# A change to a kernel

A Trainium2 kernel in raw Bass. Each change is traced through the code before it is run; then its result is given, and at the end why.

## The kernel

This version passes the check below. Parts that the changes do not touch are left out, as marked.

~~~python
import math
from contextlib import ExitStack, contextmanager
import numpy as np
import concourse.bass as bass
from concourse import mybir
F32 = mybir.dt.float32
F32R = mybir.dt.float32r
I32 = mybir.dt.int32
U32 = mybir.dt.uint32
ALU = mybir.AluOpType
ACT = mybir.ActivationFunctionType
AX = mybir.AxisListType
P = 128
HI, LO = 0, 1
# ... lines 15 to 17 left out
class Turn:
    def __init__(self, at, reg=None):
        self.at, self.reg = at, reg
    def count(self, per, more):
        if self.reg is None:
            return self.at * per + more
        return self.reg * per + (self.at * per + more)
    def before(self):
        return Turn(self.at - 1, self.reg)
# ... lines 27 to 34 left out
    def sem(name):
        used.append(nc.alloc_semaphore(name=f"{phase}_{name}"))
        return used[-1]
# ... lines 38 to 40 left out
class Fills:
# ... lines 42 to 56 left out
    def before(self, turn, kinds=None):
# ... lines 58 to 67 left out
    def until(self, turn, fill, kinds=None):
        flat = self.flat(self.which(turn))
        n = flat.index(fill) + 1
        return self.before(turn, kinds) + sum(kinds is None or f[0] in kinds for f in flat[:n])
# ... lines 72 to 78 left out
def window_attention(nc, B, T, x, Wq, bq, Wk, bk, Wv, bv, Wo, bo, x1, h2T, blanks, rest, next_weights, ctx, ctxs,
                     ctxn, craw, ctxT, space, first):
    C = x.shape[2]
    KC = C // P
# ... lines 83 to 86 left out
    WIN, D = 64, 32
    HEADS = C // D
    R0, R1 = WIN, T - WIN
    QT, KT = WIN // 2 + R1, WIN // 2 + WIN
    TB = 4
    TURNS = B // TB
# ... lines 93 to 95 left out
    HEAD = [[("N", s) for s in range(TB)] + KQ]
    FULL = [
# ... lines 98 to 102 left out
    FIRST = [[f for f in fs if not (f[0] == "A" and s < 1 or f[0] == "O" and s < 2 or f[0] == "M" and s < 3)]
             for s, fs in enumerate(FULL)]
    LAST = [[f for f in fs if f[0] not in "NKQ"] for fs in FULL]
    TAIL = [[("O", 0), ("A", 0), ("M", 0)], [("O", 1), ("M", 1)], [("M", 2)]]
    fills = Fills(HEAD, FIRST, FULL, LAST, TAIL, TURNS, 4)
# ... lines 108 to 110 left out
    HALVED = "KQVWANM"
    def back(turn, s, n):
        return (turn, s - n) if s >= n else (turn.before(), s - n + TB)
    with ExitStack() as stack:
        def sb(name, shape, dt=F32):
            return stack.enter_context(nc.sbuf_tensor(f"w_{name}", shape, dt))
        sem = stack.enter_context(semaphores(nc, "w"))
        first, _ = first
        ends = [space]
# ... lines 120 to 135 left out
        bqs, bks, bvs = sb("bqs", [P, KC]), sb("bks", [P, 1]), sb("bvs", [P, 1])
        bos = sb("bos", [T, C])
        ident = sb("ident", [P, P])
# ... lines 139 to 146 left out
        probs = sb("probs", [P, 2, HEADS // 2, WIN])
# ... lines 148 to 162 left out
        ps_t = [bank(f"ps_t{u}") for u in range(2)]
        ps_f = [bank(f"ps_f{n}") for n in range(4)]
        w_in = [sem(f"w_in{n}") for n in range(4)]
        w_hi, w_lo, b_in = sem("w_hi"), sem("w_lo"), sem("b_in")
        ident_done, power_ready, zeroed = sem("ident"), sem("power"), sem("zeroed")
# ... lines 168 to 172 left out
        st1_ready, mv1_ready, rs1_ready, h1_ready = sem("st1"), sem("mv1"), sem("rs1"), sem("h1")
        st2_ready, mv2_ready, rs2_ready, h2_ready = sem("st2"), sem("mv2"), sem("rs2"), sem("h2")
        ve1_ready, ve2_ready, pw1_ready, pw2_ready = sem("ve1"), sem("ve2"), sem("pw1"), sem("pw2")
        scores_ready, top_ready, less_ready, exp_ready = sem("scores"), sem("top"), sem("less"), sem("exp")
        total_ready, inv_ready, normed = sem("total"), sem("inv"), sem("normed")
        probsT_ready, p_raw, pT_lo = sem("probsT"), sem("p_raw"), sem("pT_lo")
        biased = sem("biased")
        fill_ready, fill_hi, fill_done = sem("fill_ready"), sem("fill_hi"), sem("fill_done")
        ctx_padded, ctx_in, ctx_ready, ctx_raw, ctx_lo = (sem("ctx_padded"), sem("ctx_in"), sem("ctx_ready"),
                                                          sem("ctx_raw"), sem("ctx_lo"))
        ctx_out = [sem(f"ctx_out{n}") for n in range(2)]
        EARLY = ["wk", "xT"] + [f"wq{c}" for c in range(KC)] + ["wv"]
        early_in = {name: sem(f"early_{name}") for name in EARLY}
# ... lines 186 to 188 left out
        for w, dst in ((Wq, wq), (Wo, wo)):
            for n in range(2):
                stages.append(([(w[n * half * P:(n + 1) * half * P, :].rearrange("(c p) n -> p c n", p=P), None)],
                               [dst[:, a, n * half:(n + 1) * half, :] for a in (HI, LO)], half))
        kv = 2 * D
        kv_src = [(w.rearrange("(c p) n -> p c n", p=P), (j, e)) for j, w in enumerate((Wk, Wv)) for e in range(2)]
# ... lines 195 to 203 left out
        def early_part(name):
# ... lines 205 to 208 left out
            if name == "xT":
                src = h2T[:, :, 0:TB * T].rearrange("c p t -> p c t")
            else:
                src = (Wk2 if name == "wk" else Wv2)[:, 0:C].rearrange("(c p) d -> p c d", p=P)
            return [first[n][:, a] for n, a in PARTS[name]], src
        with nc.Block() as block:
            loop = TURNS - 2
            @block.sync
            def _(sp):
# ... lines 218 to 259 left out
                def load_w(n, what):
                    if what == "kv":
                        for src, (j, e) in kv_src:
                            at = staged(n, 2 * KC)[:, j * KC:(j + 1) * KC, e * kv:(e + 1) * kv]
                            sp.dma_start(at, src).then_inc(w_in[n % ROOMS], 16)
# ... lines 265 to 271 left out
                for e in range(2):
                    sp.dma_start(bks[e * kv:(e + 1) * kv, :], bk.rearrange("(p a) -> p a", a=1)).then_inc(b_in, 16)
                    sp.dma_start(bvs[e * kv:(e + 1) * kv, :], bv.rearrange("(p a) -> p a", a=1)).then_inc(b_in, 16)
                sp.dma_start(bos[:], bo.rearrange("(a n) -> a n", a=1).to_broadcast([T, C])).then_inc(b_in, 16)
                for n, what in enumerate(plan[ROOMS:], ROOMS):
                    sp.wait_ge(w_lo, n - ROOMS + 1)
                    load_w(n, what)
                def store_x1(turn, s, at, f):
                    n = turn.count(TB, s)
                    n = sp.snap(n) if turn.reg is not None else n
                    sp.wait_ge(fill_done, fills.until(at, f))
                    sp.nop(nofuse=True)
                    sp.dma_start(x1[bass.ds(n, 1)].rearrange("a t c -> (a t) c"), xr[:, s, :]).then_inc(x1_out[s], 16)
                def store_h2(turn, s, at, f):
                    t = turn.count(TB * T, (s - 1) * T)
                    t = sp.snap(t) if turn.reg is not None else t
                    sp.wait_ge(fill_done, fills.until(at, f))
# ... lines 289 to 297 left out
                def load_early(names):
                    for name in names:
                        (_, _, raw), src = early_part(name)
                        sp.dma_start(raw, src).then_inc(early_in[name], 16)
                def turn_of(turn, last=False):
                    for s, fs in enumerate(fills.lists[fills.which(turn)]):
                        if last and s == 1:
                            sp.wait_ge(fill_ready, fills.until(turn, ("V", 0)))
                            sp.wait_ge(h1_ready, TB * TURNS)
                            sp.wait_ge(w_lo, len(plan))
# ... lines 308 to 344 left out
            def _(pool):
                make_identity(pool, ident[:], ident_done)
                pool.wait_ge(power_ready, 1)
                def factors(turn, s, mv, rs, nb, mv_ready, ve_ready, pw_ready, rs_ready):
# ... lines 349 to 351 left out
                    pool.tensor_scalar(rs[:, par, :], mv[:, par, 1:2], EPS, None, ALU.add).then_inc(ve_ready, 1)
# ... lines 353 to 363 left out
                def add_bias(turn, s):
                    pool.wait_ge(xr_in[s], turn.count(16, 16))
                    pool.nop(nofuse=True)
                    pool.tensor_tensor(xr[:, s, :], xr[:, s, :], bos[:], ALU.add).then_inc(biased, 1)
                def low_ctx(turn, s):
                    pool.wait_ge(ctx_raw, turn.count(TB, s + 1))
                    pool.nop(nofuse=True)
                    hi, lo = (ctxT[:, s % 2, a].rearrange("p c s -> p (c s)") for a in (HI, LO))
                    pool.tensor_tensor(lo, craw, hi.bitcast(F32), ALU.subtract).then_inc(ctx_lo, 1)
                def low_probs(turn, s):
                    for u in range(2):
                        pool.wait_ge(p_raw, turn.count(8, 2 * s + u + 1))
                        pool.nop(nofuse=True)
                        pool.tensor_tensor(pT[:, LO, 4 * u:4 * u + 4, :], praw[:, 4 * u:4 * u + 4, :],
                                           pT[:, HI, 4 * u:4 * u + 4, :].bitcast(F32), ALU.subtract).then_inc(pT_lo, 1)
# ... lines 379 to 418 left out
            def twice(a, stride):
                parts, batches, columns = a.ap
                return bass.AP(tensor=a.tensor, offset=a.offset, ap=[parts, batches, [stride, 2], columns])
            def places(f, b):
                kind, n = f
                if kind == "K":
                    src = b[:, 0:TB * KT].rearrange("p (b t) -> p b t", b=TB)
                    return [(src[D * j:D * (j + 1), :, 32 * w:32 * w + WIN],
                             *[kd[D * j:D * (j + 1), a, :, w, WIN * j:WIN * (j + 1)] for a in (HI, LO)],
                             bks[D * j:D * (j + 1), :]) for w in range(2) for j in range(4)]
                if kind == "Q":
                    src = b[:, 0:TB * QT].rearrange("p (b t) -> p b t", b=TB)
                    return [(src[:, :, 0:R0], *[qa[:, a, n, :, 0:R0] for a in (HI, LO)], bqs[:, n:n + 1]),
                            (src[:, :, WIN // 2:QT], *[qb[:, a, n, :, R0:T] for a in (HI, LO)], bqs[:, n:n + 1])]
                if kind == "W":
                    src = b[:, 0:TB * WIN].rearrange("p (b t) -> p b t", b=TB)
                    return [(twice(src[WIN * g:WIN * (g + 1), :, D * g:D * (g + 1)], 0),
                             *[twice(vd[WIN * g:WIN * (g + 1), a, :, n, 0, D * g:D * (g + 1)], P + WIN)
                               for a in (HI, LO)], None) for g in range(2)]
                src = b[:, 0:KC * T].rearrange("p (c t) -> p c t", c=KC)
                if kind == "N":
                    return [(src, *[hT[:, a, :, n, :] for a in (HI, LO)], None)]
                if kind == "A":
                    par = (n - 1) % 2
                    return [(src, *[oT[:, par, a] for a in (HI, LO)], None)]
                batch = (n - 3) % TB
                return [(src, hs[:, batch // 2, :, (batch % 2) * T:(batch % 2 + 1) * T], None, None)]
            @block.scalar
            def _(act):
                def both_windows(b, j):
                    w0 = b[D * j:D * (j + 1), 0:TB * KT].rearrange("p (b t) -> p b t", b=TB)[:, :, 0:WIN]
                    parts, batches, keys = w0.ap
                    return bass.AP(tensor=w0.tensor, offset=w0.offset, ap=[parts, batches, [WIN // 2, 2], keys])
                def fill(turn, f):
                    b = ps_f[fills.bank(turn, f)]
                    act.wait_ge(fill_ready, fills.until(turn, f))
                    if f[0] == "V":
                        src = b[0:WIN, 0:TB * KT].rearrange("p (b t) -> p b t", b=TB)[:, :, 0:WIN]
                        act.activation(vt[:, 0], twice(src, 0), ACT.Identity, bias=bvs[0:WIN, :]).then_inc(fill_hi, 1)
                        return
                    if f[0] == "M" and f[1] % 2 and not (turn.reg is None and turn.at == 0):
                        act.wait_ge(h2_out[((f[1] - 3) % TB) // 2], turn.count(16, 0) if f[1] == 3 else turn.count(16, -16))
                    if f[0] == "K":
                        for j in range(4):
                            last = act.activation(kd[D * j:D * (j + 1), HI, :, :, WIN * j:WIN * (j + 1)], both_windows(b, j),
                                                  ACT.Identity, bias=bks[D * j:D * (j + 1), :])
                        last.then_inc(fill_hi, 1)
                        return
                    for src, hi, lo, bias in places(f, b):
                        if bias is None:
                            last = act.activation(hi, src, ACT.Copy)
                        else:
                            last = act.activation(hi, src, ACT.Identity, bias=bias)
                    last.then_inc(fill_hi, 1)
                def probsT(turn, s):
                    for u in range(2):
                        act.wait_ge(probsT_ready, turn.count(8, 2 * s + u + 1))
                        rows = ps_t[u][:, 0:4 * T].rearrange("p (c t) -> p c t", c=4)
                        act.activation(pT[:, HI, 4 * u:4 * u + 4, :], rows, ACT.Copy)
                        if not (turn.reg is None and turn.at == 0 and s == 0):
                            act.wait_ge(pT_lo, turn.count(8, 2 * s + u - 1))
                        act.activation(praw[:, 4 * u:4 * u + 4, :], rows, ACT.Copy).then_inc(p_raw, 1)
# ... lines 481 to 491 left out
                def exps(turn, s):
                    for u in range(2):
                        act.wait_ge(less_ready, turn.count(8, 2 * s + u + 1))
                        act.activation(probs[0:T, u], probs[0:T, u], ACT.Exp, scale=SCALE).then_inc(exp_ready, 1)
# ... lines 496 to 542 left out
                def split(n, what):
                    arrivals = sum(len(kv_src) if plan[m] == "kv" else 1 for m in range(n % ROOMS, n + 1, ROOMS))
                    act.wait_ge(w_in[n % ROOMS], 16 * arrivals)
                    if what == "kv":
                        act.activation(wk[:, HI], staged(n, 2 * KC)[:, 0:KC], ACT.Copy)
                        act.activation(wv[:, HI], staged(n, 2 * KC)[:, KC:2 * KC], ACT.Copy).then_inc(w_hi, 1)
                    else:
                        act.activation(what[1][HI], staged(n, half), ACT.Copy).then_inc(w_hi, 1)
                def high_early(names):
                    for name in names:
                        (hi, _, raw), _ = early_part(name)
                        act.wait_ge(early_in[name], 16)
                        act.activation(hi, raw, ACT.Copy).then_inc(early_hi, 1)
# ... lines 556 to 578 left out
            def _(dve):
# ... lines 580 to 585 left out
                def split(n, what):
                    dve.wait_ge(w_hi, n + 1)
                    if what == "kv":
                        dve.tensor_tensor(wk[:, LO], staged(n, 2 * KC)[:, 0:KC], wk[:, HI].bitcast(F32), ALU.subtract)
                        dve.tensor_tensor(wv[:, LO], staged(n, 2 * KC)[:, KC:2 * KC], wv[:, HI].bitcast(F32),
                                          ALU.subtract).then_inc(w_lo, 1)
                    else:
                        dve.tensor_tensor(what[1][LO], staged(n, half), what[1][HI].bitcast(F32), ALU.subtract) \
                            .then_inc(w_lo, 1)
# ... lines 595 to 599 left out
                def stats1(turn, s):
                    dve.wait_ge(xa_in[s], turn.count(16, 16))
                    if not (turn.reg is None and turn.at == 0 and s < 2):
                        dve.wait_ge(h1_ready, turn.count(TB, s - 1))
                    stats(turn, s, xa, st1, mv1, st1_ready, mv1_ready)
                def fill(turn, f):
                    b = ps_f[fills.bank(turn, f)]
                    dve.wait_ge(fill_hi, fills.until(turn, f, HALVED))
                    if f[0] == "M":
                        dve.wait_ge(fill_done, fills.until(turn, f) - 1)
                        dve.nop(nofuse=True)
                        dve.memset(mark[:], 0.0).then_inc(fill_done, 1)
                        return
                    if f[0] == "V":
                        src = b[0:WIN, 0:TB * KT].rearrange("p (b t) -> p b t", b=TB)[:, :, WIN // 2:WIN // 2 + WIN]
                        dve.tensor_scalar(vt[:, 1], twice(src, 0), bvs[0:WIN, :], None, ALU.add).then_inc(fill_done, 1)
                        return
                    for src, hi, lo, bias in places(f, b):
                        if bias is None:
                            last = dve.tensor_tensor(lo, src, hi.bitcast(F32), ALU.subtract)
                        else:
                            last = dve.scalar_tensor_tensor(out=lo, in0=src, scalar=bias, in1=hi.bitcast(F32),
                                                            op0=ALU.add, op1=ALU.subtract)
                    last.then_inc(fill_done, 1)
                def less_top(turn, s):
                    for u in range(2):
                        n = turn.count(8, 2 * s + u + 1)
                        scores = ps_s[u][0:T, :].rearrange("p (h k) -> p h k", k=WIN)
                        dve.wait_ge(scores_ready, n)
# ... lines 629 to 632 left out
                        dve.tensor_tensor(probs[0:T, u], scores,
                                          top[:, u, :].unsqueeze(2).to_broadcast([T, HEADS // 2, WIN]),
                                          ALU.subtract).then_inc(less_ready, 1)
                def totals(turn, s, u):
                    n = turn.count(8, 2 * s + u + 1)
                    dve.wait_ge(exp_ready, n)
                    dve.tensor_reduce(total[:, u, :], probs[0:T, u], AX.X, ALU.add).then_inc(total_ready, 1)
                    dve.wait_ge(total_ready, n)
                    dve.reciprocal(inv[:, u, :], total[:, u, :]).then_inc(inv_ready, 1)
                def residual(at, f, turn, s):
                    dve.wait_ge(fill_ready, fills.until(at, f))
                    dve.wait_ge(biased, turn.count(TB, s + 1))
                    dve.tensor_tensor(xr[:, s, :], ps_f[fills.bank(at, f)][0:T, :], xr[:, s, :], ALU.add) \
                        .then_inc(fill_done, 1)
                    dve.wait_ge(fill_done, fills.until(at, f))
# ... lines 648 to 673 left out
                def low_early(names):
                    for name in names:
                        (hi, lo, raw), _ = early_part(name)
                        dve.wait_ge(early_hi, EARLY.index(name) + 1)
                        dve.tensor_tensor(lo, raw, hi.bitcast(F32), ALU.subtract).then_inc(early_lo, 1)
# ... lines 679 to 688 left out
                dve.wait_ge(w_lo, len(plan))
# ... lines 690 to 698 left out
            def _(pe):
# ... lines 700 to 704 left out
                def fill(turn, f):
                    kind, n = f
                    k = fills.free(turn, f)
                    if not (isinstance(k, int) and k == 0):
                        pe.wait_ge(fill_done, k)
# ... lines 710 to 719 left out
                    elif kind in "KV":
                        w = wk if kind == "K" else wv
                        if kind == "K":
                            pe.wait_ge(fill_done, fills.until(turn, ("N", TB - 1)))
# ... lines 724 to 729 left out
                    elif kind == "W":
                        pe.wait_ge(fill_done, fills.until(turn, ("V", 0)))
# ... lines 732 to 735 left out
                    elif kind == "A":
                        at, s = back(turn, n, 1)
                        pe.wait_ge(pT_lo, at.count(8, 2 * s + 2))
                        if s == 0:
                            pe.wait_ge(fill_done, fills.until(at, ("W", 1)))
# ... lines 741 to 746 left out
                    else:
                        at, s = back(turn, n, 2)
                        a_turn, a_step = (at, s + 1) if s + 1 < TB else (Turn(at.at + 1, at.reg), 0)
                        pe.wait_ge(fill_done, fills.until(a_turn, ("A", a_step)))
                        if turn.reg is None and (turn.at, n) == (0, 2):
                            pe.wait_ge(w_lo, len(plan))
# ... lines 753 to 755 left out
                def scores(turn, s):
                    if s == 0:
                        pe.wait_ge(fill_done, fills.until(turn.before(), ("Q", KC - 1)))
# ... lines 759 to 815 left out
    KC = C // P
    shapes = {"wq": [P, 2, KC, 2 * C], "xT": [P, 2, KC, 4 * T], "wk": [P, 2, CC, C], "wv": [P, 2, CC, C]}
    tensors, at = {}, space
# ... lines 819 to 824 left out
def cross_attention(nc, B, T, S, h2T, ctxs, ctxT, space, first, mask, Wq, Wk, Wv, Wo, wg, base, mid, result, room, sums, last_sum, kept, W, W_in, experts):
    D = 128
    C = h2T.shape[0] * P
    KC = C // P
# ... lines 829 to 831 left out
    E = wg.shape[1]
# ... lines 833 to 838 left out
    NKC = len(CHUNKS)
    WIDE = NKC * P
# ... lines 841 to 846 left out
    TILES = B * T // P
# ... lines 848 to 889 left out
    HEAD = [("K", 0, g) for g in range(G)] + [("Q", 0, h) for h in range(H)] + [("V", 0, 0)]
    TAIL = [("L", TILES - 3, 0), ("R", TILES - 2, 0), ("L", TILES - 2, 0), ("R", TILES - 1, 0), ("L", TILES - 1, 0)]
    ORDER = HEAD + [f for i in range(STEPS) for f in early_fills(i) + late_fills(i)] + \
# ... lines 893 to 896 left out
    HALVED = {f: n for n, f in enumerate(f for f in ORDER if f[0] not in "RL")}
    BANKS = 2
    def until(f):
        return PLACE[f] + 1
# ... lines 901 to 905 left out
        at = b * T % RING
# ... lines 907 to 932 left out
    with ExitStack() as stack:
        def sb(name, shape, dt=F32):
            return stack.enter_context(nc.sbuf_tensor(f"x_{name}", shape, dt))
        sem = stack.enter_context(semaphores(nc, "x"))
        first, at = first
        wq, xT, wk, wv = (first[name] for name in ("wq", "xT", "wk", "wv"))
        ends = [at]
        def placed(name, shape, dt=F32):
            ends.append(ends[-1] + 4 * math.prod(shape[1:]))
# ... lines 942 to 947 stand in the diff
        wo_raw = nc.alloc_sbuf_tensor_at("x_wo_raw", [P, H, C], F32, offset=nc.sbuf_base - 4 * H * C)
        UNITS_QX = 2 * KC * (H * D + T4) // C
# ... lines 950 to 954 left out
        kT = sb("kT", [P, 2, G, SE], F32R)
        v = sb("v", [P, 2, VRING, G * D], F32R)
# ... lines 957 to 962 stand in the diff
        bias = sb("bias", [T, 4])
        total = sb("total", [T, 4])
# ... lines 965 to 971 left out
        ps_t = [bank(f"ps_t{h}") for h in range(2)]
# ... lines 973 to 976 left out
        w_hi, w_lo = sem("w_hi"), sem("w_lo")
# ... lines 978 to 985 left out
        fill_ready, fill_hi, fill_done = sem("fill_ready"), sem("fill_hi"), sem("fill_done")
# ... lines 987 to 1025 left out
        with nc.Block() as block:
            @block.sync
            def _(sp):
                def load_experts(units):
                    for u in units:
                        e, o = divmod(u, KC)
                        sp.dma_start(experts[:, u, :], W[e, o * P:(o + 1) * P, :]).then_inc(W_in[e], 16)
# ... lines 1033 to 1039 left out
                def load_ctxT(b):
                    sp.wait_ge(fill_ready, until(("V", b - 2, NKC - 1)))
                    sp.dma_start(ctxT[:, b % 2].rearrange("p a c s -> p (a c s)").bitcast(F32), ctxs[b % B]) \
                        .then_inc(ctxT_in[b % 2], 16)
                def load_x(quad):
                    sp.wait_ge(fill_ready, until(("Q", quad - 1, H - 1)))
# ... lines 1046 to 1048 left out
                def load_base(tile):
# ... lines 1050 to 1053 left out
                    if TILES + 2 <= tile < HALVES * TILES - 1:
                        sp.wait_ge(kept[tile % 2], 16 * ((tile - TILES) // 2))
                    sp.dma_start(sum_of(tile)[:, 0:C], tile_rows(base if tile < TILES else mid, tile)) \
                        .then_inc(base_in[tile % 2], 16)
                def store(tile):
# ... lines 1059 to 1061 left out
                    else:
                        t = tile - TILES
                        sp.wait_ge(gate_ready, t + 1)
                        sp.dma_start(result[t * P:(t + 1) * P, :], sum_of(tile)).then_inc(kept[tile % 2], 16)
# ... lines 1066 to 1069 left out
                for b in range(NB):
# ... lines 1071 to 1074 left out
                    if b == B - 4:
                        sp.wait_ge(fill_ready, until(("Q", B // QUAD - 1, H - 1)))
# ... lines 1077 to 1080 left out
                    if b == B - 1:
                        sp.wait_ge(fill_ready, until(("V", B - 1, NKC - 1)))
# ... lines 1083 to 1094 left out
                    if b == B - 2:
                        for n in range(PIECES["k"]):
                            sp.wait_ge(fill_ready, until(("K", B - 1, n)))
# ... lines 1098 to 1140 left out
            def _(act):
                def split(piece):
                    kind, half, n = piece
                    hi, lo = weight(piece)
# ... lines 1145 to 1153 left out
                def fill(f):
# ... lines 1155 to 1161 left out
                    src, dst = source(f, ps_f[bank_of(f)])
# ... lines 1163 to 1214 left out
            def _(dve):
# ... lines 1216 to 1219 left out
                def split(piece):
                    hi, lo = weight(piece)
# ... lines 1222 to 1253 left out
                def fill(f):
# ... lines 1255 to 1259 left out
                    src, dst = source(f, ps_f[bank_of(f)])
                    dve.wait_ge(fill_hi, halved(f))
                    dve.tensor_tensor(dst[LO], src, dst[HI].bitcast(F32), ALU.subtract).then_inc(fill_done, 1)
                def add(tile):
# ... lines 1264 to 1278 left out
                def maxima(i):
                    for h in range(2):
# ... lines 1281 to 1286 left out
                        dve.tensor_tensor_reduce(out=probs[0:T, m, 0:SE], in0=ps_s[h][0:T, 0:SE], in1=mrow[i // G % 2][:],
                                                 scale=1.0, scalar=-3.0e38, op0=ALU.add, op1=ALU.max,
# ... lines 1289 to 1356 left out
            def _(pe):
                pe.wait_ge(ident_done, 2)
                seen = [0]
                def weights(kind, half, piece=None):
# ... lines 1361 to 1363 left out
                    if seen[0] < n:
                        pe.wait_ge(w_lo, n)
# ... lines 1366 to 1370 left out
                def fill(f):
                    kind, at, n = f
                    if PLACE[f] >= BANKS:
# ... lines 1374 to 1378 left out
                        else:
                            pe.wait_ge(fill_done, halved(held))
# ... lines 1381 to 1425 left out
                def scores(i):
                    b, g = divmod(i, G)
                    pe.wait_ge(fill_done, halved(("K", b, g)))
                    t = b % QUAD * T
                    for h in range(2):
                        n = 2 * i + h
                        if b % QUAD == 0:
                            pe.wait_ge(fill_done, halved(("Q", b // QUAD, 2 * g + h)))
# ... lines 1434 to 1437 left out
                def probsT(i):
                    for h in range(2):
                        n = 2 * i + h
                        pe.wait_ge(normed, n + 1)
# ... lines 1442 to 1449 stand in the diff
                    if g == 0:
                        pe.wait_ge(fill_done, halved(("V", b, NKC - 1)))
# ... lines 1452 to 1454 left out
                    product(ps_o[:, 0:T2], [(v[0:rows, a, v_slot(b, c), g * D:(g + 1) * D], pT[0:rows, b_, c, :])
                                            for c, (_, rows) in enumerate(CHUNKS) for a, b_ in PASSES]).then_inc(pv_ready, 1)
# ... lines 1457 to 1486 left out
def expert_ffn(nc, B, T, C, x2r, kept, logits, space, experts, W_in, W, b, out):
# ... lines 1488 to 1490 left out
    KC = C // P
    E = W.shape[0]
    TILES = N // P
    SLOTS = TILES + E - 1
# ... lines 1495 to 1502 stand in the diff
        def bank(name):
            return stack.enter_context(nc.psum_tensor(f"m_{name}", [P, 512], F32))
        sem = stack.enter_context(semaphores(nc, "m", kept + W_in))
        wT = [sb("wT_hi", [P, E, KC, KC, P], F32R),
              nc.alloc_sbuf_tensor_at("m_wT_lo", [P, E, KC, KC, P], F32R, offset=space)]
        bias = sb("bias", [P, E, C])
        rows = sb("rows", [P, U, R])
        h = sb("h", [P, 2, C])
# ... lines 1511 to 1516 stand in the diff
        before = sb("before", [P, E, TILES])
        summed = sb("summed", [P, E, TILES])
        resets = sb("resets", [P, E, TILES])
        like = sb("like", [P, TILES, E])
        places = sb("places", [P, TILES, E])
# ... lines 1522 to 1529 left out
        ends = sb("ends", [P, SLOTS, E])
# ... lines 1531 to 1538 left out
        at_lane = y[:].rearrange("p a c -> p (a c)").bitcast(BF16)[:, 0:TILES * P].rearrange("p (t s) -> p t s", t=TILES)
        found = y[:].rearrange("p a c -> p (a c)")[:, TILES * P // 2:TILES * P // 2 + 3 * SLOTS] \
            .rearrange("p (a k) -> p a k", a=3)
        at_tile = h[:].rearrange("p a c -> p (a c)").bitcast(BF16)[:, 0:TILES * 2 * SLOTS] \
            .rearrange("p (t a k) -> p t a k", t=TILES, a=2)
        assert TILES * P // 2 + 3 * SLOTS <= Y * C and TILES * 2 * SLOTS <= 4 * C
        ps_t = [bank(f"t{n}") for n in range(2)]
        ps_y = [bank(f"y{n}") for n in range(2)]
        ps_r = [bank(f"r{n}") for n in range(2)]
        ps_i = bank("i")
        ps_w = ps_t + ps_y
# ... lines 1550 to 1556 stand in the diff
        rows_in = [sem(f"rows_in{n}") for n in range(U)]
        out_done = [sem(f"out_done{n}") for n in range(Y)]
        h_ready, rT_ready, rT_hi, rT_lo = sem("h_ready"), sem("rT_ready"), sem("rT_hi"), sem("rT_lo")
        y_ps, y_biased, y_ready = sem("y_ps"), sem("y_biased"), sem("y_ready")
        def transposed(u, a):
            e, o = divmod(u, KC)
            return wT[a][:, e, o]
        def w_bank(u):
            return ps_w[u % 4][:].rearrange("p (c t) -> p c t", c=KC)
        with nc.Block() as block:
            @block.sync
            def _(sp):
                sp.dma_start(experts[:, UNITS - 1, :], W[E - 1, C - P:C, :]).then_inc(W_in[E - 1], 16)
# ... lines 1570 to 1573 left out
            def _(pool):
# ... lines 1575 to 1586 left out
                pool.iota(kinds[:], pattern=[[1, SLOTS]], base=0, channel_multiplier=0,
# ... lines 1588 to 1592 left out
                pool.iota(spare[:], pattern=[[0, (SLOTS + Y - 1) // Y], [P, Y]], base=N + P, channel_multiplier=1,
                          allow_small_or_imprecise_dtypes=True).then_inc(iota_done, 1)
                pool.iota(steps[:].rearrange("p t e -> p (t e)"), pattern=[[1, SLOTS], [0, E]], base=0,
                          channel_multiplier=0, allow_small_or_imprecise_dtypes=True).then_inc(iota_done, 1)
                def gather(k):
# ... lines 1598 to 1614 stand in the diff
                    pool.indirect_dma_start(out=out, out_offset=bass.IndirectOffsetOnAxis(ap=index[:, k:k + 1], axis=0),
                                            in_=y[:, k % Y, :], in_offset=None).then_inc(out_done[k % Y], 16)
                    if k + U < SLOTS:
                        gather(k + U)
                for n in range(Y):
# ... lines 1620 to 1630 stand in the diff
                        act.wait_ge(y_ps, k - 1)
                    act.activation(rT[:, k % 2, HI], ps_t[k % 2][:].rearrange("p (c t) -> p c t", c=KC), ACT.Copy) \
                        .then_inc(rT_hi, 1)
            @block.vector
            def _(dve):
# ... lines 1636 to 1644 left out
                def low_w(u):
                    dve.wait_ge(w_hi, u + 1)
                    dve.tensor_tensor(transposed(u, LO), w_bank(u), transposed(u, HI).bitcast(F32), ALU.subtract) \
                        .then_inc(w_lo, 1)
# ... lines 1649 to 1654 left out
                dve.tensor_tensor(chosen[:], places[:], over_e(best[:]), ALU.is_equal).then_inc(chosen_ready, 1)
# ... lines 1656 to 1663 left out
                tiles = number[:, 0].rearrange("p a e -> p (a e)")
# ... lines 1665 to 1690 left out
                for t in range(TILES):
                    dve.tensor_scalar(at_lane[:, t, :], lane[:], in_tile[:, t:t + 1], None, ALU.is_equal) \
                        .then_inc(lanes_ready, 1)
                dve.wait_ge(iota_done, 7)
                link(dve.tensor_tensor(ends[:], steps[:], over_t(past, SLOTS), ALU.is_ge))
                link(dve.tensor_reduce(ownerf[:], ends[:], AX.X, ALU.add))
                link(dve.tensor_scalar(ownerf[:], ownerf[:], float(E - 1), None, ALU.min))
                dve.tensor_copy(owner[:], ownerf[:]).then_inc(owner_ready, 1)
                dve.wait_ge(inverted, 1)
                a, b_ = ps_i[:, 0:SLOTS], ps_i[:, SLOTS:2 * SLOTS]
                dve.scalar_tensor_tensor(out=found[:, 0, :], in0=a, scalar=0.0, in1=spare[:, 0:SLOTS],
                                         op0=ALU.is_equal, op1=ALU.mult)
                dve.tensor_scalar(found[:, 1, :], a, float(P), -float(P), ALU.mult, ALU.add)
                link(dve.tensor_copy(found[:, 2, :], b_))
# ... lines 1705 to 1711 stand in the diff
                    if k >= 2:
                        dve.wait_ge(rT_ready, k - 1)
                    dve.tensor_scalar(h[:, k % 2, :], rows[:, k % U, 0:C], rows[:, k % U, MEAN:MEAN + 1],
                                      rows[:, k % U, RSTD:RSTD + 1], ALU.subtract, ALU.mult).then_inc(h_ready, 1)
                def copy_rT(k):
                    dve.wait_ge(rT_hi, k + 1)
                    dve.tensor_tensor(rT[:, k % 2, LO], ps_t[k % 2][:].rearrange("p (c t) -> p c t", c=KC),
                                      rT[:, k % 2, HI].bitcast(F32), ALU.subtract).then_inc(rT_lo, 1)
                def finish(k):
# ... lines 1721 to 1728 left out
                    dve.scalar_tensor_tensor(out=y[:, k % Y, :], in0=y[:, k % Y, :], scalar=rows[:, k % U, GATE:GATE + 1],
                                             in1=rows[:, k % U, 0:C], op0=ALU.mult, op1=ALU.add).then_inc(y_ready, 1)
# ... lines 1731 to 1735 left out
                for k in range(SLOTS):
                    if k + 2 < SLOTS:
                        normal(k + 2)
                    if k + 1 < SLOTS:
                        copy_rT(k + 1)
                    finish(k)
            @block.tensor
            def _(pe):
# ... lines 1744 to 1776 stand in the diff
                        last = pe.transpose(ps_t[k % 2][:, c * P:(c + 1) * P], h[:, k % 2, c * P:(c + 1) * P], ident[:])
                    last.then_inc(rT_ready, 1)
                def product(k):
# ... lines 1780 to 1784 left out
                    for m, (a, b_, c) in enumerate(jobs):
# ... lines 1786 to 1795 left out
def decoder_block(nc, x, ctx_1024, mask, attn_Wq, attn_bq, attn_Wk, attn_bk, attn_Wv, attn_bv, attn_Wo, attn_bo,
                  xattn_Wq, xattn_Wk, xattn_Wv, xattn_Wo, ffn_wg, ffn_W, ffn_b, out):
    B, T, C = x.shape
    S = ctx_1024.shape[1]
    E = ffn_W.shape[0]
# ... lines 1801 to 1810 left out
    with nc.sbuf_tensor("room", [P, C + N // P * E + C // P * E], F32) as room, \
            nc.sbuf_tensor("sums", [P, 2, C + 3], F32) as sums, \
            nc.sbuf_tensor("ctxT", [P, 2, 2, CC, SE], F32R) as ctxT:
        ctxn = room[:, 0:-(-S // P) * CC * P].rearrange("p (c d) -> p c d", d=CC * P)
        craw = sums[:].rearrange("p a c -> p (a c)")[:, 0:CC * SE]
        with nc.sbuf_tensor("space", [P, SPACE // 4], F32):
# ... lines 1817 to 1822 left out
            kept = [nc.alloc_semaphore(name=f"kept{n}") for n in range(2)]
            W_in = [nc.alloc_semaphore(name=f"W_in{e}") for e in range(E)]
            experts = nc.alloc_sbuf_tensor_at("experts", [P, C // P * E, C], F32, offset=space)
# ... lines 1826 to 1834 left out
def kernel(**inputs):
# ... lines 1836 to 1851 left out
    B, T, C = inputs['x'].shape
    return got[0][:B * T].reshape(B, T, C)
~~~

## The check

Each version is built for the chip and then run in the instruction-level simulator with its race detector on. The run must end, and the outputs must be finite and agree with the reference within bounds. A version can fail by a data race, a semaphore race, a deadlock, NaN or inf, wrong values, a read of memory that it has not written, or a refusal by the build. The simulator fills memory that was never written with NaN and refuses most reads of bytes that still belong to an earlier tile.

## Change 1, to the kernel above

~~~diff
--- before.py
+++ after.py
@@ -942,6 +942,7 @@
             return nc.alloc_sbuf_tensor_at(f"x_{name}", shape, dt, offset=ends[-2])
         mrow = [placed("mrow0", [T, SE]), sb("mrow1", [T, SE])]
         ident = placed("ident", [P, P])
+        ident_r = nc.alloc_sbuf_tensor_at("x_ident_r", [P, P], F32R, offset=ends[-1] - 4 * P)
         weight_of = placed("weight_of", [P, E])
         assert ends[-1] <= space + SPACE
         wo = sb("wo", [P, 2, H, C], F32R)
@@ -957,6 +958,7 @@
         qT = sb("qT", [P, 2, H, T4], F32R)
         oT = sb("oT", [P, 2, H, RING], F32R)
         probs = sb("probs", [P, 4, WIDE])
+        probs_r = nc.alloc_sbuf_tensor_at("x_probs_r", [P, 4, WIDE], F32R, offset=nc.sbuf_base - 4 * 4 * WIDE)
         pT = sb("pT", [P, 2, NKC, T2], F32R)
         mraw = sb("mraw", [T, S], mdt)
         top = sb("top", [T, 4])
@@ -1442,8 +1444,8 @@
                         if i:
                             pe.wait_ge(pT_lo, n - 1)
                         for c in range(NKC):
-                            last = pe.transpose(ps_t[h][:, c * T:(c + 1) * T],
-                                                probs[0:T, n % 4, c * P:(c + 1) * P], ident[0:T, 0:T])
+                            last = pe.transpose(ps_t[h][:, c * T:(c + 1) * T].bitcast(F32R),
+                                                probs_r[0:T, n % 4, c * P:(c + 1) * P], ident_r[0:T, 0:T])
                         last.then_inc(probsT_ready, 1)
                 def pv(i):
                     b, g = divmod(i, G)
@@ -1495,8 +1497,8 @@
     BF16 = mybir.dt.bfloat16
     U = 7
     Y = 4
-    POOLED = 16
-    SOON = 3
+    OWN = 15
+    INVERT_AT = range(8, 12)
     with ExitStack() as stack:
         def sb(name, shape, dt=F32):
             return stack.enter_context(nc.sbuf_tensor(f"m_{name}", shape, dt))
@@ -1511,6 +1513,7 @@
         rT = sb("rT", [P, 2, 2, KC, P], F32R)
         y = sb("y", [P, Y, C])
         ident = sb("ident", [P, P])
+        minus = sb("minus", [P, P], F32R)
         owner = sb("owner", [P, SLOTS], I32)
         index = sb("index", [P, SLOTS], U32)
         order = sb("order", [P, TILES, E])
@@ -1550,7 +1553,8 @@
         UNITS = E * KC
         resets_done = sem("resets_done")
         const_done, tri_done, iota_done = sem("const"), sem("tri"), sem("iota")
-        w_ready, w_hi, w_raw, w_pooled, w_lo = sem("w_ready"), sem("w_hi"), sem("w_raw"), sem("w_pooled"), sem("w_lo")
+        w_ready, w_hi, w_left, w_own, w_lo = sem("w_ready"), sem("w_hi"), sem("w_left"), sem("w_own"), sem("w_lo")
+        minus_ready = sem("minus_ready")
         chain, chosen_ready, ranked = sem("chain"), sem("chosen"), sem("ranked")
         lanes_ready, inverted, index_ready, owner_ready = sem("lanes"), sem("inverted"), sem("index"), sem("owner")
         bias_in = sem("bias_in")
@@ -1598,17 +1602,10 @@
                     pool.indirect_dma_start(out=rows[:, k % U, :], out_offset=None, in_=x2r,
                                             in_offset=bass.IndirectOffsetOnAxis(ap=index[:, k:k + 1], axis=0)) \
                         .then_inc(rows_in[k % U], 16)
-                for u in range(POOLED):
-                    if u == POOLED - SOON:
-                        for n in range(2):
-                            pool.wait_ge(kept[n], 16 * len(range(n, TILES, 2)))
-                        pool.wait_ge(index_ready, 1)
-                        for k in range(SOON):
-                            gather(k)
-                    pool.wait_ge(w_raw, u + 1)
-                    pool.tensor_tensor(transposed(u, LO), transposed(u, LO).bitcast(F32), transposed(u, HI).bitcast(F32),
-                                       ALU.subtract).then_inc(w_pooled, 1)
-                for k in range(SOON, U):
+                for n in range(2):
+                    pool.wait_ge(kept[n], 16 * len(range(n, TILES, 2)))
+                pool.wait_ge(index_ready, 1)
+                for k in range(U):
                     gather(k)
                 for k in range(SLOTS):
                     pool.wait_ge(y_ready, k + 1)
@@ -1620,11 +1617,16 @@
                     pool.wait_ge(out_done[n], 16 * len(range(n, SLOTS, Y)))
             @block.scalar
             def _(act):
+                def own_low(u):
+                    act.wait_ge(w_left, u + 1)
+                    act.activation(transposed(u, LO), w_bank(u), ACT.Copy).then_inc(w_own, 1)
+                act.wait_ge(const_done, 2)
+                act.activation(minus[:], ident[:], ACT.Copy, scale=-1.0).then_inc(minus_ready, 1)
                 for u in range(UNITS):
                     act.wait_ge(w_ready, u + 1)
                     act.activation(transposed(u, HI), w_bank(u), ACT.Copy).then_inc(w_hi, 1)
-                    if u < POOLED:
-                        act.activation(transposed(u, LO).bitcast(F32), w_bank(u), ACT.Copy).then_inc(w_raw, 1)
+                    if 1 <= u <= OWN:
+                        own_low(u - 1)
                 for k in range(SLOTS):
                     act.wait_ge(rT_ready, k + 1)
                     if k >= 2:
@@ -1705,7 +1707,7 @@
                 link(dve.tensor_tensor(found[:, 0, :], found[:, 0, :], found[:, 1, :], ALU.add))
                 link(dve.tensor_tensor(found[:, 0, :], found[:, 0, :], found[:, 2, :], ALU.add))
                 dve.tensor_copy(index[:], found[:, 0, :]).then_inc(index_ready, 1)
-                for u in range(POOLED, UNITS):
+                for u in range(OWN, UNITS):
                     low_w(u)
                 def normal(k):
                     dve.wait_ge(rows_in[k % U], 16 * (k // U + 1))
@@ -1744,33 +1746,44 @@
                 def transpose_w(u):
                     if u % KC == 0:
                         pe.wait_ge(W_in[u // KC], 16 * KC)
-                    if 4 <= u < POOLED + 4:
-                        pe.wait_ge(w_raw, u - 3)
+                    if 4 <= u < OWN + 4:
+                        pe.wait_ge(w_own, u - 3)
                     elif u >= 4:
-                        pe.wait_ge(w_lo, u - POOLED - 3)
+                        pe.wait_ge(w_lo, u - OWN - 3)
                     for c in range(KC):
-                        last = pe.transpose(ps_w[u % 4][:, c * P:(c + 1) * P], experts[:, u, c * P:(c + 1) * P], ident[:])
+                        last = pe.matmul(ps_w[u % 4][:, c * P:(c + 1) * P], experts[:, u, c * P:(c + 1) * P], ident[:],
+                                         start=c == 0, stop=c == KC - 1, is_transpose=True)
                     last.then_inc(w_ready, 1)
+                def take_high(u):
+                    pe.wait_ge(w_hi, u + 1)
+                    pe.matmul(ps_w[u % 4][:], minus[:], transposed(u, HI).rearrange("p c k -> p (c k)"),
+                              start=False, stop=True, skip_group_check=True).then_inc(w_left, 1)
+                def invert(tiles):
+                    for t in tiles:
+                        pe.wait_ge(lanes_ready, t + 1)
+                        last = pe.matmul(ps_i[:, 0:2 * SLOTS], at_lane[:, t, :], at_tile[:, t].rearrange("p a k -> p (a k)"),
+                                         start=t == 0, stop=t == TILES - 1)
+                    if tiles[-1] == TILES - 1:
+                        last.then_inc(inverted, 1)
                 pe.wait_ge(tri_done, 2)
                 pe.wait_ge(chosen_ready, 1)
                 choice = chosen[:].rearrange("p t e -> p (t e)")
                 pe.matmul(ps_r[0][:, 0:TILES * E], lower[:], choice, start=True, stop=True)
                 pe.matmul(ps_r[1][:, 0:TILES * E], ones[:], choice, start=True, stop=True).then_inc(ranked, 1)
                 pe.wait_ge(const_done, 2)
-                for u in range(POOLED + 4):
+                pe.wait_ge(minus_ready, 1)
+                for u in range(UNITS):
                     transpose_w(u)
-                for t in range(TILES):
-                    pe.wait_ge(lanes_ready, t + 1)
-                    last = pe.matmul(ps_i[:, 0:2 * SLOTS], at_lane[:, t, :], at_tile[:, t].rearrange("p a k -> p (a k)"),
-                                     start=t == 0, stop=t == TILES - 1)
-                last.then_inc(inverted, 1)
-                for u in range(POOLED + 4, UNITS):
-                    transpose_w(u)
+                    if 1 <= u <= OWN:
+                        take_high(u - 1)
+                    if u in INVERT_AT:
+                        n = -(-TILES // len(INVERT_AT))
+                        invert(range(n * (u - INVERT_AT[0]), min(n * (u - INVERT_AT[0] + 1), TILES)))
                 def transpose(k):
                     pe.wait_ge(h_ready, k + 1)
                     if k == 0:
-                        pe.wait_ge(w_lo, UNITS - POOLED)
-                        pe.wait_ge(w_pooled, POOLED)
+                        pe.wait_ge(w_lo, UNITS - OWN)
+                        pe.wait_ge(w_own, OWN)
                     if k >= 2:
                         pe.wait_ge(rT_lo, k - 1)
                     for c in range(KC):
~~~

### Trace

1. Hunks in order.
- `ident_r`: F32R name placed over `ident`. `probs_r`: F32R name placed over `probs`.
- cross `probsT`: the transpose reads `probs_r` and `ident_r`, and its output is bitcast to F32R in `ps_t[h]`.
- Constants: `POOLED`/`SOON` become `OWN = 15` and `INVERT_AT = range(8, 12)`.
- New SBUF tile `minus` [P,P] F32R, 512 bytes per partition.
- Semaphores: `w_raw`, `w_pooled` become `w_left`, `w_own`; `minus_ready` is added.
- Pool loses its subtraction loop; gathers run directly.
- Scalar: makes `minus`, and copies LO for units 0..14 from PSUM.
- Vector: `low_w` starts at unit 15.
- PE: `transpose_w` uses one start per bank, `take_high` is added, the inversion is spread over units 8..11, and the first `transpose` waits change.

2. Alias addresses. `placed` appends the new end to `ends`, so just after `ident = placed("ident", [P, P])` the last end is the end of `ident`; minus 4·128 = 512 bytes is its start. `probs` is [P, 4, WIDE] F32, 16·WIDE bytes, and `probs_r` starts at `nc.sbuf_base - 4 * 4 * WIDE` directly after that allocation. WIDE is NKC·128, so the size is a multiple of 2048 and needs no padding. The idiom matches `x_wo_raw`, which steps back from `sbuf_base` after `wo`. Both names cover exactly their target.

3. Who writes these bytes? `ident_r` is never written under its own name. PE begins with `pe.wait_ge(ident_done, 2)`, so the identity bytes are complete. `probs` rows come through `pe.wait_ge(normed, n + 1)`, unchanged, and the slice `[0:T, n % 4, c*P:(c+1)*P]` is the same as before. Reuse of the four slots is guarded by the same completion semaphores. By address, every byte read is written and ordered.

4. Does the F32R transpose lose low bits? Input, identity and output view are all 4-byte F32R, and the Trainium skill's PSUM page says transposes write the input dtype uncast. The scalar and vector engines then split the result into HI and LO. Should the identity product nevertheless round, the probabilities would carry only F32R precision; the skill does not give that width. The uncast statement speaks for equality. A builder rule that F32R operands must be produced rounded is conceivable; the printed code already DMAs `ctxT` through `.bitcast(F32)` and `ctxT` is an F32R tile, which does not settle engine-written F32 data. Some risk remains here.

5. PSUM bits in `transpose_w`. Each bank holds KC·128 = 512 columns, so KC = 4. c=0 has start=True: the bits of the whole bank are cleared and columns 0..127 written. c=1..3 have start=False on columns whose bits are clear, so they overwrite and set bits. The PSUM page's non-accumulating transposes are those of 1- and 2-byte elements; it says an fp32 transpose did set the bit. After c=3 all 512 columns hold the transposed weights with bits set. Four starts would have cleared earlier columns' bits, and the new `start=c == 0` avoids that.

6. `take_high(u)`: `minus[:]` is the stationary operand, −I, and HI(u) flattens to [128,512]. The matmul computes −HI with start=False, and all bits are set, so the bank becomes W − HI. HI is already an F32R value, so the product by −1 keeps it. Output is 512 fp32, one bank. The group was closed by stop at c=3, and `skip_group_check=True` covers reopening it. The result is the residual Pool previously computed; scalar writes it to F32R LO, as the old subtraction did.

7. Is `minus` ready and legal? Scalar waits `const_done` 2, the value PE waits on before using `ident`. Copy with an immediate scale of −1.0 gives −I. PE waits `minus_ready` 1 before any unit. That closes it.

8. First trips. PE: T(0); T(1), then `take_high(0)` waits `w_hi` 1; T(2), `take_high(1)`; T(3), `take_high(2)`; T(4) waits `w_own` 1. Scalar: HI(0), HI(1), then own(0) waits `w_left` 1, giving `w_own` 1. T(4) therefore starts after own(0) has read bank 0. HI(1) needs only `w_ready` 2, issued before `take_high(0)`. No cycle.

9. Middle and last trips. At u=10, T(10) waits `w_own` 7, i.e. unit 6, which held bank 2; right. At u=15, PE runs T(15) and `take_high(14)`; scalar runs HI(15) and own(14), so `w_own` ends at 15. T(18) waits `w_own` 15, unit 14, bank 2. T(19) waits `w_lo` 19−18 = 1, which is `low_w(15)`, bank 3. Each later unit u waits for unit u−4. The old code ran `range(POOLED + 4)`, so UNITS is at least 20 and every own copy is reached.

10. Bank collisions. Scalar reading HI(u) finishes before `take_high(u)` because of `w_hi` u+1. Scalar's own copy waits `w_left`. Vector's `low_w` for u≥15 waits `w_hi` u+1, and PE does not touch that bank again until `w_lo`. No two engines share a bank at one time.

11. LO overlays the expert weights. `experts` and `m_wT_lo` are placed at `space`; `experts[:, u, :]` and `wT_lo[:, e, o]` are both 512 floats at unit e·KC+o. own(u) writes after `w_left`, which follows T(u) on PE, so the overwritten unit has been read. For u≥15 the `w_hi` chain gives the same.

12. Inversion moved earlier. Could PE wait on `lanes_ready` at u=8 while vector waits on PE? Printed vector order is the lane loop, then `inverted`, then `low_w(15)`; the lanes need `ranked`, issued before the unit loop. Scalar blocked at `w_ready` does not block the printed lane code. Vector previously had to reach the lanes without any `w_lo` as well. `ps_i` is its own bank, so interleaving groups does not clear its bits. The chunks are ceil(TILES/4); an empty final chunk would break `tiles[-1]`. TILES is not printed. A T of 96 would give TILES = 3B/4, and 12 or 24 split into four full chunks. TILES = 6 would not, so the closure is by likelihood only. When the last chunk is nonempty it ends at TILES−1 and raises `inverted` once.

13. Pool. The `kept` and `index_ready` waits precede all seven gathers; `rows` slots 0..6 are distinct. `index_ready` follows `inverted`, independent of Pool once the iotas are done.

14. Final reads. At k=0, PE waits `w_lo` UNITS−15 and `w_own` 15, so all LO data and all four `ps_w` banks are free before `ps_t` reuse. `at_lane` in `y` and `at_tile` in `h` are overwritten only after `inverted`. Growth is 512 bytes.

15. Weighing. The riskiest new access is the accumulation onto a transposed bank; `start=c == 0` with `w_hi` and `w_left` closes it. The F32R aliases and the unprinted TILES leave a residual build or precision risk. The forecast is a pass.

Verdict before the run: it passes the check (chance of passing: 73 in 100).

### Result

The version read memory that it had not written, or went out of bounds.

~~~text
RuntimeError: Attempt to read data for sbuf tensor x_ident_r_3770 (id: 62) accessed memory that's potentially conflicting with
  - x_ident_3769 (line 942, 
~~~

## Trying a fix

The message names a read through `x_ident_r_3770` (id 62) whose bytes conflict with `x_ident_3769`, placed at line 942; the text is cut after that. Change 1 allocates `ident_r` at `ends[-1] - 4 * P`, the exact 512 bytes of `ident`. The identity is written under `ident`, and nothing writes `ident_r`, so when `probsT` passes `ident_r[0:T, 0:T]` to `pe.transpose`, the bytes still belong to `x_ident`. Waiting on `ident_done` orders the write but does not change that ownership. `probs_r` is placed alike: `probs` receives the data, `probs_r` only reads it. A repair must read each tensor under the name that was written, as F32R. A `.bitcast(F32R)` on the two operands does so without touching any producer, and both second allocations can go.

~~~diff
--- before.py
+++ after.py
@@ -943,5 +943,4 @@
         mrow = [placed("mrow0", [T, SE]), sb("mrow1", [T, SE])]
         ident = placed("ident", [P, P])
-        ident_r = nc.alloc_sbuf_tensor_at("x_ident_r", [P, P], F32R, offset=ends[-1] - 4 * P)
         weight_of = placed("weight_of", [P, E])
         assert ends[-1] <= space + SPACE
@@ -959,5 +958,4 @@
         oT = sb("oT", [P, 2, H, RING], F32R)
         probs = sb("probs", [P, 4, WIDE])
-        probs_r = nc.alloc_sbuf_tensor_at("x_probs_r", [P, 4, WIDE], F32R, offset=nc.sbuf_base - 4 * 4 * WIDE)
         pT = sb("pT", [P, 2, NKC, T2], F32R)
         mraw = sb("mraw", [T, S], mdt)
@@ -1446,5 +1444,6 @@
                         for c in range(NKC):
                             last = pe.transpose(ps_t[h][:, c * T:(c + 1) * T].bitcast(F32R),
-                                                probs_r[0:T, n % 4, c * P:(c + 1) * P], ident_r[0:T, 0:T])
+                                                probs[0:T, n % 4, c * P:(c + 1) * P].bitcast(F32R),
+                                                ident[0:T, 0:T].bitcast(F32R))
                         last.then_inc(probsT_ready, 1)
                 def pv(i):
~~~

Both operands now name the tensors that were written, so the conflict between `x_ident_r` and `x_ident` cannot arise, and `probs` is read under its own name too. Addresses, shapes, waits and space are unchanged. The remaining risk is the build: it may demand that F32R operands come from F32R writes, and `probs` and `ident` are F32 tiles. The expert part of the change has not yet been shown to run either. A pass is more likely than not. Chance of passing: 66 in 100.

The patched version was refused by the build.

~~~text
DOES NOT COMPILE: [INTERNAL_ERROR] [NCC_INLA001] Unhandled exception with message: === BIR verification failed ===
Reason: Instruction output is consumed by FP32r matmult I-19083 but is not rounded to FP32r
Instruction: I-4368
Opcode: TensorScalarAffineSelect
Instruction Source: (TensorScalarAffineSelect: I-4368)Source Kernel "kernel:"File "kernel.py",line 30
Output index: 0
Argument AP:
Access Pattern: [[128,128],[1,128]]
Offset: 0
Memory Location: {x_ident_3769}@SB<0,100736>(128x512)#Internal DebugInfo: <x_ident_3769||[128, 128]>
[cut]
~~~

### A second try, on top of the first

The run shows that the first fault is gone: the message no longer names `x_ident_r`. Another fault, which the separate names had hidden from the build, now shows. The build says that FP32r matmult I-19083 consumes an output not rounded to FP32r. Its writer I-4368, a TensorScalarAffineSelect, wrote `x_ident_3769`, of 128 by 512 bytes; the rest is cut. `placed("ident", [P, P])` and `sb("probs", [P, 4, WIDE])` are F32 tiles, and the printed F32R tiles are engine-written as F32R. A bitcast on the reader changes no writer. The printed cross lines hold no writer of `ident` and none of the later writes of `probs`, so rounding them there would need left-out lines. The F32R reading in `probsT` is therefore the fault itself: operands and output go back to F32, exact for the probabilities. The expert part of the change stays whole.

~~~diff
--- before.py
+++ after.py
@@ -1443,7 +1443,6 @@
                             pe.wait_ge(pT_lo, n - 1)
                         for c in range(NKC):
-                            last = pe.transpose(ps_t[h][:, c * T:(c + 1) * T].bitcast(F32R),
-                                                probs[0:T, n % 4, c * P:(c + 1) * P].bitcast(F32R),
-                                                ident[0:T, 0:T].bitcast(F32R))
+                            last = pe.transpose(ps_t[h][:, c * T:(c + 1) * T],
+                                                probs[0:T, n % 4, c * P:(c + 1) * P], ident[0:T, 0:T])
                         last.then_inc(probsT_ready, 1)
                 def pv(i):
~~~

The cross transpose again reads and writes F32, as in the version that passed, so no FP32r consumer of `ident` or `probs` remains there. In the expert part `minus` and HI are F32R tiles written as F32R, so the same build rule should accept `take_high`. What stays open is unproven code: the sum onto the transposed bank, the moved inversion with an unprinted `TILES`, and the new semaphores. The trace closes most of that, so a pass is likely. Chance of passing: 83 in 100.

The patched version passed the check.

The run confirms that the patched version builds and agrees with the reference; it was not run on a chip. The patch cures both refusals by giving up the F32R transpose in the cross `probsT`, which stands again as before the change. It keeps the whole expert part, so this run tests the expert hunks without the cross ones. Try 1's claim that a bitcast sufficed failed in the build. Its "must read each tensor under the name that was written" is too strict: writing the bytes through the new F32R name before the read would also answer the first refusal, but the writers stand in left-out lines. Try 2's "The run shows that the first fault is gone" does not follow, since that version was refused by the build, before the simulator could reach the read; it is the diff that removes `x_ident_r`. Its "therefore the fault itself" is too wide as well: an F32R read is refused here because the writer does not round to F32R. Try 2's "the printed F32R tiles are engine-written as F32R" is too wide: `load_ctxT` fills `ctxT` by DMA through `.bitcast(F32)`.

## Why change 1 failed

The deciding rule is the check's: most reads of bytes that still belong to an earlier tile are refused, the read through `ident_r` here among them, and the simulator goes by the owning tensor, whatever order the bytes have. Before the change the transpose read both operands under the names that had been written.

The first try's run gives a second rule, the build's: an output such as this TensorScalarAffineSelect's, which an FP32r matmul consumes, must be rounded to FP32r where it is produced; the DMA that fills `ctxT` through `.bitcast(F32)` passes. An F32 operand into plain `ps_t[h]` never came under it.

On a chip an operand is a start address with steps, as the Trainium skill's SBUF page describes. The bytes there are the finished identity, ordered by `ident_done`, so this refusal is the checker's alone. Whether an F32R transpose keeps every low bit is a separate matter, which no run shows.

The trace in hindsight. Step 3 went wrong. It observed that "`ident_r` is never written under its own name" and then closed with "By address, every byte read is written and ordered." It assumed that the checker goes by address, although the check's own text speaks of bytes that "still belong to an earlier tile".

Step 2 leaned on `x_wo_raw` as the same idiom. That line shows only that such a placement builds; it does not show a read through a name never written. The contrast was printed in the expert code: `m_wT_lo` also lies over `experts`, yet each unit is written as `transposed(u, LO)` before PE reads it.

Step 4 called a builder rule on rounded F32R operands conceivable. That rule exists: it refused the first try, once the operands were read under their own names. It was not what failed in the changed version.

Step 15 named the accumulation onto a transposed bank as the riskiest new access. The patched version keeps `take_high` and `INVERT_AT` and passes, so neither that nor step 12's open `TILES` was a fault under this check.

To carry over. When a change lays a second tensor name over a live one with `alloc_sbuf_tensor_at`, look for a write through the new name before its first read; under this simulator, bytes written through the old name still belong to the old tensor, however well the read is ordered. Where an F32R matmul or transpose reads the bytes, a bitcast on the reader does not round them: look also at whether the engine instruction that produced them writes F32R.
